# A change to a kernel

A Trainium2 kernel in raw Bass. Each change is traced through the code before it is run; then its result is given, and at the end why.

## The inputs

From the reference program:

~~~python
kernel_name = 'mk_adaln_d1_jaxref_r8_610ca8'
~~~

The reference program's inputs, by name, type and shape:

~~~text
L0_attn_hidden_states: float32 [1, 1024, 512]
L0_attn_scales_q: float32 [4, 4096]
L0_attn_scales_k: float32 [4, 1024]
L0_attn_scales_v: float32 [4, 1024]
L0_attn_scales_o: float32 [32, 512]
L0_attn_qw_q: int32 [512, 4096]
L0_attn_qw_k: int32 [512, 1024]
L0_attn_qw_v: int32 [512, 1024]
L0_attn_qw_o: int32 [4096, 512]
L0_ffn_W_gate: float16 [1792, 512]
L0_ffn_W_up: float16 [1792, 512]
L0_ffn_W_down: float16 [512, 1792]
L0_c: float32 [1, 512]
L0_wmod: float32 [512, 3072]
~~~

## The kernel

This version passes the check below. Parts that the changes do not touch are left out, as marked.

~~~python
from contextlib import ExitStack
import concourse.bass as bass
from concourse import mybir
ALU = mybir.AluOpType
ACT = mybir.ActivationFunctionType
AX = mybir.AxisListType
F32 = mybir.dt.float32
F32R = mybir.dt.float32r
BF16 = mybir.dt.bfloat16
F16 = mybir.dt.float16
I32 = mybir.dt.int32
P = 128
S, H = 1024, 512
NH, NKV, HD = 32, 8, 128
HPG = NH // NKV
M = 1792
KT = H // P
ST = S // P
QB = 512
NB = S // QB
TPB = QB // P
UNITS = NB * HPG
TILES = UNITS * TPB
JOBS = 2 + 2 * HPG
JWK, JWV, JWQ, JWO = 0, 1, 2, 2 + HPG
SCALE = float(HD) ** -0.5
# ... lines 27 to 30 left out
def f32(ap):
    return ap.bitcast(F32)
# ... lines 33 to 35 left out
    def sbuf(self, name, shape, dt=F32):
        return self.ctx.enter_context(self.nc.sbuf_tensor(name, shape, dt))
    def psum(self, name, shape, dt=F32):
        return self.ctx.enter_context(self.nc.psum_tensor(name, shape, dt))
    def sem(self, name):
        return self.ctx.enter_context(self.nc.semaphore(name))
def normalise_phase(nc, tag, x_dram, x_sb, wmod_dram, c_dram, ident, hT_hi, hT_lo):
    ctx = ExitStack()
    with ctx:
        al = Allocator(nc, ctx)
        sbuf, psum, sem = al.sbuf, al.psum, (lambda n: al.sem(tag + n))
# ... lines 47 to 74 left out
        def _(dve):
# ... lines 76 to 95 left out
            dve.tensor_scalar(scale1[:, :], ps_mod[:, KT:2 * KT], 1.0, None, ALU.add).then_inc(mod_copied, 1)
            for n in range(NB * KT):
# ... lines 98 to 100 left out
                dve.tensor_tensor(hT_lo[:, kt, c], z[:, n % 2, :], f32(hT_hi[:, kt, c]),
                                  ALU.subtract).then_inc(lo_done, 1)
        @block.scalar
        def _(act):
            for b in range(NB):
                half = slice(b * TPB, (b + 1) * TPB)
                act.wait_ge(var_done, b + 1)
                act.activation(std[:, half], std[:, half], ACT.Sqrt).then_inc(std_done, 1)
# ... lines 109 to 111 left out
            for n in range(NB * KT):
                b, kt = n // KT, n % KT
# ... lines 114 to 116 left out
                act.activation(z[:, n % 2, :], ps_t[:, n % 2, :], ACT.Identity, bias=mod[:, kt:kt + 1],
                               scale=scale1[:, kt:kt + 1]).then_inc(modulated, 1)
                act.wait_ge(modulated, n + 1)
                act.copy(hT_hi[:, kt, b * QB:(b + 1) * QB], z[:, n % 2, :]).then_inc(hi_done, 1)
        @block.tensor
        def _(pe):
            pe.wait_ge(silu_done, 1)
            for j in range(2 * KT):
                for kt in range(KT):
                    mm = pe.matmul(ps_mod[:, j:j + 1], wmod[:, kt, j * P:(j + 1) * P], c_silu[:, kt:kt + 1],
                                   start=(kt == 0), stop=(kt == KT - 1))
            mm.then_inc(mod_ready, 1)
            for n in range(NB * KT):
                b, kt = n // KT, n % KT
# ... lines 131 to 134 left out
                for t in range(TPB):
                    mm = pe.transpose(ps_t[:, n % 2, t * P:(t + 1) * P], xn[:, b * TPB + t, kt * P:(kt + 1) * P],
                                      ident[:, :])
                mm.then_inc(turned, 1)
def chunks_of(n):
    b, t = n // (HPG * TPB), n % TPB
    first = n if b == 0 else HPG * TPB + 2 * (n - HPG * TPB)
    width = b * TPB + t + 1
    return [(first + k, TPB * k, min(TPB, width - TPB * k)) for k in range(b + 1)]
CHUNKS = HPG * TPB * 3
def attention_phase(nc, hT_hi, hT_lo, acc, ident, identb, maskb, wjobs, sjobs, cos_dram, sin_dram, r_scratch):
    ctx = ExitStack()
    with ctx:
        al = Allocator(nc, ctx)
        sbuf, psum, sem = al.sbuf, al.psum, al.sem
        cosT, sinT = sbuf("cosT", [P, S]), sbuf("sinT", [P, S])
        kT_hi, kT_lo = sbuf("kT_hi", [P, S], F32R), sbuf("kT_lo", [P, S], F32R)
        v_hi, v_lo = sbuf("v_hi", [P, ST, HD], F32R), sbuf("v_lo", [P, ST, HD], F32R)
        wk_hi, wk_lo = sbuf("wk_hi", [P, KT, HD], F32R), sbuf("wk_lo", [P, KT, HD], F32R)
        wv_hi, wv_lo = sbuf("wv_hi", [P, KT, HD], F32R), sbuf("wv_lo", [P, KT, HD], F32R)
        wq_hi = [sbuf(f"wq_hi{h}", [P, KT, HD], F32R) for h in range(HPG)]
        wq_lo = [sbuf(f"wq_lo{h}", [P, KT, HD], F32R) for h in range(HPG)]
        wo_hi = [sbuf(f"wo_hi{h}", [P, H], F32R) for h in range(HPG)]
        wo_lo = [sbuf(f"wo_lo{h}", [P, H], F32R) for h in range(HPG)]
# ... lines 159 to 167 stand in the diff
        r_spread = sbuf("r_spread", [P, 2, QB])
        neg_max = sbuf("neg_max", [P, 2])
        row_sum = sbuf("row_sum", [P, 2, TPB])
        row_recip = sbuf("row_recip", [P, 2, TPB])
# ... lines 172 to 178 stand in the diff
            sem(n) for n in ("k_proj", "k_swapped", "k_cos", "k_sin", "k_roped", "k_hi_done", "k_lo_done"))
        v_proj, v_copied, v_turned, v_hi_done, v_lo_done = (
            sem(n) for n in ("v_proj", "v_copied", "v_turned", "v_hi_done", "v_lo_done"))
        q_proj, q_swapped, q_cos, q_sin, q_roped, q_hi_done, q_lo_done = (
            sem(n) for n in ("q_proj", "q_swapped", "q_cos", "q_sin", "q_roped", "q_hi_done", "q_lo_done"))
        scores_ready, max_ready, probs_ready = sem("scores_ready"), sem("max_ready"), sem("probs_ready")
        turn_ready, turn_hi, turn_lo = sem("turn_ready"), sem("turn_hi"), sem("turn_lo")
        recip_ready, r_stored, r_loaded = sem("recip_ready"), sem("r_stored"), sem("r_loaded")
        ctx_ready, ctx_scaled, ctx_hi_done, ctx_lo_done = (
# ... lines 188 to 204 stand in the diff
            elif k == JWV:
                hi, lo = wv_hi, wv_lo
            elif k < JWO:
                hi, lo = wq_hi[k - JWQ], wq_lo[k - JWQ]
# ... lines 209 to 444 stand in the diff
                out = SCORES[n % 2]
                if t == 0:
# ... lines 447 to 455 stand in the diff
                for c0 in range(0, width, 512):
# ... lines 457 to 471 stand in the diff
                    mm.then_inc(turn_ready, 1)
            def times_v(g, u, side):
# ... lines 474 to 480 stand in the diff
                for j in range(tiles):
                    at = j + TPB * (1 - b)
                    pe.matmul(CTX[:, c], v_hi[:, j, :], pT_hi[:, at, c], start=(j == 0), stop=False)
                    pe.matmul(CTX[:, c], v_hi[:, j, :], pT_lo[:, at, c], start=False, stop=False)
                    mm = pe.matmul(CTX[:, c], v_lo[:, j, :], pT_hi[:, at, c], start=False, stop=(j == tiles - 1))
                if side == 1:
                    mm.then_inc(ctx_ready, 1)
            def project_out(tt, out):
                q = slice(tt * P, (tt + 1) * P)
                for h in range(HPG):
                    pe.matmul(out, ctx_hi[:, h, q], wo_hi[h][:, :], start=(h == 0), stop=False)
# ... lines 492 to 536 stand in the diff
    with ctx:
        al = Allocator(nc, ctx)
        xin = al.sbuf(tag + "xin", [P, ST, H])
        x_loaded, scaled, added = al.sem(tag + "x_loaded"), al.sem(tag + "scaled"), al.sem(tag + "added")
        block = ctx.enter_context(nc.Block())
        @block.sync
        def _(sp):
            sp.dma_start(xin[:, :, :], x_dram.rearrange("(t p) n -> p t n", p=P)).then_inc(x_loaded, 16)
        @block.vector
        def _(dve):
            for i in range(ST):
                dve.tensor_tensor(acc[:, i, :], acc[:, i, :], gate, ALU.mult).then_inc(scaled, 1)
                if i == 0:
                    dve.wait_ge(x_loaded, 16)
                dve.wait_ge(scaled, i + 1)
                dve.tensor_tensor(acc[:, i, :], acc[:, i, :], xin[:, i, :], ALU.add).then_inc(added, 1)
            dve.wait_ge(added, ST)
def gate_phase(nc, gates, wga_dram, wgb_dram, c_dram):
    ctx = ExitStack()
    with ctx:
# ... lines 557 to 561 left out
        loaded, silu_done, ready, step = (al.sem("g_" + n) for n in ("loaded", "silu_done", "ready", "step"))
        block = ctx.enter_context(nc.Block())
        @block.sync
        def _(sp):
            sp.dma_start(c_col[:, :], c_dram).then_inc(loaded, 16)
            for i, w in enumerate((wga_dram, wgb_dram)):
                sp.dma_start(wgate[:, :, i * H:(i + 1) * H], w.rearrange("(t p) n -> p t n", p=P)).then_inc(loaded, 16)
        @block.scalar
        def _(act):
# ... lines 571 to 573 left out
        def _(pe):
            pe.wait_ge(silu_done, 1)
            for i in range(2):
                for kt in range(KT):
                    mm = pe.matmul(ps_g[:, i, :], c_silu[:, kt:kt + 1].to_broadcast([P, P]),
                                   wgate[:, kt, i * H:(i + 1) * H], start=(kt == 0), stop=(kt == KT - 1))
            mm.then_inc(ready, 1)
        @block.vector
        def _(dve):
            dve.wait_ge(ready, 1)
            dve.tensor_scalar(sign[:, :, :], ps_g[:, :, :], 0.0, 2.0, ALU.is_ge, ALU.mult).then_inc(step, 1)
            dve.tensor_scalar(mag[:, :, :], ps_g[:, :, :], -1.0, None, ALU.mult).then_inc(step, 1)
# ... lines 586 to 590 left out
            dve.scalar_tensor_tensor(out=gates[:, :, :], in0=sign[:, :, :], scalar=-1.0, in1=mag[:, :, :],
                                     op0=ALU.add, op1=ALU.mult).then_inc(step, 1)
            dve.wait_ge(step, 5)
def ffn_phase(nc, hT_hi, hT_lo, x, gate, ffn_dram, out_dram):
    ctx = ExitStack()
    with ctx:
        al = Allocator(nc, ctx)
        sbuf, psum, sem = al.sbuf, al.psum, (lambda n: al.sem("ffn_" + n))
# ... lines 599 to 605 left out
        ps = psum("ffn_ps", [P, 8, 512])
# ... lines 607 to 612 left out
        def over_steps(eng, body, first=0, after=None):
# ... lines 614 to 628 left out
            def body(b, i, s):
                if isinstance(i, int):
                    if b == NB - 1:
                        return
                    i_next = 0
                else:
                    i_next = i + 1
                sp.wait_ge(down_cast, b * MT + i * 2 + s + 1)
                sp.dma_start(raw[:, s, :], ffn_dram[i_next * 2 + s]).then_inc(loaded[s], 16)
# ... lines 638 to 645 left out
            def body(b, i, s):
                m = b * MT + i * 2 + s
                act.wait_ge(gate_up, m + 1)
                act.activation(gated[:, s, :], ps[:, 2 * s, :], ACT.Silu).then_inc(silued, 1)
                act.wait_ge(product, m + 1)
                act.copy(mid_hi[s][:, :], mid[:, s, :]).then_inc(hi_done, 1)
# ... lines 652 to 659 left out
            def body(b, i, s):
                m = b * MT + i * 2 + s
                end = isinstance(i, int) and i == PAIRS - 1 and b == NB - 1
                dve.wait_ge(silued, m + 1)
                dve.tensor_tensor(mid[:, s, :], gated[:, s, :], ps[:, 2 * s + 1, :], ALU.mult).then_inc(product, 1)
                if not end:
                    cast_gu(b * PAIRS + i + 2, s)
                if not (end and s == 1):
                    if not (isinstance(m, int) and m == 0):
                        dve.wait_ge(down, m)
                    cast_down(1 - s)
                dve.wait_ge(hi_done, m + 1)
                dve.tensor_tensor(mid_lo[s][:, :], mid[:, s, :], f32(mid_hi[s][:, :]), ALU.subtract).then_inc(lo_done, 1)
# ... lines 673 to 684 left out
        def _(pe):
            def project(b, i, s):
# ... lines 687 to 697 left out
                mm.then_inc(gate_up, 1)
            def project_down(m, s, first=False, last=False):
# ... lines 700 to 704 left out
                mm.then_inc(down, 1)
            def body(b, i, s):
                project(b, i, s)
                m = b * MT + i * 2 + s
                if isinstance(i, int) and i == 0 and s == 0:
                    return
                first = isinstance(i, int) and i == 0
                if first and b:
                    pe.wait_ge(added, b * TPB)
                project_down(m - 1, 1 - s, first=first)
# ... lines 715 to 717 left out
def build(nc, x, wmod, c, wjobs, sjobs, ffn, cos, sin, ident_dram, masks_dram, r_scratch, out):
    ctx = ExitStack()
    with ctx:
        al = Allocator(nc, ctx)
        hT_hi, hT_lo = al.sbuf("hT_hi", [P, KT, S], F32R), al.sbuf("hT_lo", [P, KT, S], F32R)
        acc = al.sbuf("acc", [P, ST, H])
        ident = al.sbuf("ident", [P, P])
        masks = al.sbuf("masks", [P, 2, P], BF16)
        consts_loaded = al.sem("consts_loaded")
        with nc.Block() as block:
            @block.sync
            def _(sp):
                sp.dma_start(ident[:, :], ident_dram).then_inc(consts_loaded, 16)
                sp.dma_start(masks[:, :, :], masks_dram).then_inc(consts_loaded, 16)
                sp.wait_ge(consts_loaded, 32)
# ... lines 733 to 739 left out
def kernel(L0_attn_hidden_states, L0_attn_scales_q, L0_attn_scales_k, L0_attn_scales_v, L0_attn_scales_o,
# ... lines 741 to 747 left out
    def scale_by_head(s, heads):
        return s.reshape(KT, heads, HD).transpose(1, 0, 2).reshape(heads, H)
    def jobs(k, v, q, o):
        return np.ascontiguousarray(np.concatenate(
            [k[:, None], v[:, None], q.reshape(NKV, HPG, *q.shape[1:]), o.reshape(NKV, HPG, *o.shape[1:])], axis=1))
    def array(a):
        return np.asarray(a)
    wjobs = jobs(by_head(array(L0_attn_qw_k), NKV), by_head(array(L0_attn_qw_v), NKV),
                 by_head(array(L0_attn_qw_q), NH), array(L0_attn_qw_o).reshape(NH, HD, H))
    sjobs = jobs(scale_by_head(array(L0_attn_scales_k), NKV), scale_by_head(array(L0_attn_scales_v), NKV),
                 scale_by_head(array(L0_attn_scales_q), NH), array(L0_attn_scales_o))
    def ffn_side(w):
        return w.reshape(MT, P, KT, P).transpose(0, 3, 2, 1).reshape(MT, P, H)
# ... lines 761 to 768 stand in the diff
    masks = np.zeros((P, 2, P), bf16)
    masks[:, 0] = np.eye(P)
    masks[:, 1] = np.triu(np.full((P, P), 1e37), 1)
    arrays = {"x": array(L0_attn_hidden_states)[0], "wmod": array(L0_wmod), "c": np.ascontiguousarray(array(L0_c).reshape(KT, P).T), "wjobs": wjobs,
              "sjobs": sjobs, "ffn": ffn, "cos": cos, "sin": sin, "ident": np.eye(P, dtype=np.float32), "masks": masks}
    nc = bacc.Bacc("TRN2", target_bir_lowering=False, num_devices=1)
    aps = {n: nc.dram_tensor("in_" + n, a.shape, mybir.dt.from_np(a.dtype), kind="ExternalInput").ap()
           for n, a in arrays.items()}
    r_scratch = nc.dram_tensor("r_scratch", (2, QB), F32, kind="Internal").ap()
    out = nc.dram_tensor("out", (S, H), F32, kind="ExternalOutput").ap()
    build(nc, aps["x"], aps["wmod"], aps["c"], aps["wjobs"], aps["sjobs"], aps["ffn"], aps["cos"], aps["sin"],
          aps["ident"], aps["masks"], r_scratch, out)
    r = run_bass_kernel_spmd(nc, [{"in_" + n: a for n, a in arrays.items()}], core_ids=[0])
    return r.results[0]["out"].reshape(1, S, H)
~~~

## The check

Each version is built for the chip and then run in the instruction-level simulator with its race detector on. The run must end, and the outputs must be finite and agree with the reference within bounds. A version can fail by a data race, a semaphore race, a deadlock, NaN or inf, wrong values, a read of memory that it has not written, or a refusal by the build. The simulator fills memory that was never written with NaN and refuses most reads of bytes that still belong to an earlier tile. The race detector takes semaphore waits and drains, with what follows from them, as order. Queue order serves between TensorE's matmuls and transposes, except in the row-tile case below; on another engine it does not order a compute instruction's write after an earlier compute instruction's read, whatever the distance. It also counts as data races, when nothing orders them, two engines on one PSUM bank and 32-partition quadrant, reads included; two matmuls from different row tiles of one tiling mode into one bank and quadrant; and two Pool instructions in which different Q7 cores both read or both write the same 16 partitions, the cores being counted from each operand's start partition. A wait on an engine's compute instruction covers its earlier compute instructions. Most reads of SBUF or PSUM bytes last written under another tensor's name are refused, padding included.

## Change 1, to the kernel above

~~~diff
--- before.py
+++ after.py
@@ -159,9 +159,11 @@
         w_int, w_scale = sbuf("w_int", [P, 2, H], I32), sbuf("w_scale", [P, 2, H])
         w_full = sbuf("w_full", [P, 2, H])
         qT_hi, qT_lo = sbuf("qT_hi", [P, 2, QB], F32R), sbuf("qT_lo", [P, 2, QB], F32R)
-        swapped, roped, sined = sbuf("swapped", [P, QB]), sbuf("roped", [P, QB]), sbuf("sined", [P, QB])
+        swapped, roped = sbuf("swapped", [P, QB]), sbuf("roped", [P, QB])
+        cosed, sined = sbuf("cosed", [P, QB]), sbuf("sined", [P, QB])
         probs = sbuf("probs", [P, 2, S])
         vT = probs[:, 0, :]
+        roped_k = sbuf("roped_k", [P, NB, QB])
         pT_hi, pT_lo = sbuf("pT_hi", [P, ST, QB], F32R), sbuf("pT_lo", [P, ST, QB], F32R)
         ctx_hi, ctx_lo = sbuf("ctx_hi", [P, HPG, QB], F32R), sbuf("ctx_lo", [P, HPG, QB], F32R)
         ctx_full = sbuf("ctx_full", [P, QB])
@@ -172,7 +174,7 @@
         ps = psum("ps", [P, 8, 512])
         SCORES = [ps[:, 0:2, :].rearrange("p a n -> p (a n)"), ps[:, 2:4, :].rearrange("p a n -> p (a n)")]
         TURN, CTX, PROJ = [ps[:, 4, :], ps[:, 5, :]], ps[:, 6, :], ps[:, 7, :]
-        tables_loaded, zeroed = sem("tables_loaded"), sem("zeroed")
+        tables_loaded = sem("tables_loaded")
         w_loaded = [sem("w_loaded0"), sem("w_loaded1")]
         w_dequant, w_hi_done, w_lo_done = sem("w_dequant"), sem("w_hi_done"), sem("w_lo_done")
         k_proj, k_swapped, k_cos, k_sin, k_roped, k_hi_done, k_lo_done = (
@@ -188,17 +190,42 @@
             sem(n) for n in ("ctx_ready", "ctx_scaled", "ctx_hi_done", "ctx_lo_done"))
         out_ready, out_added = sem("out_ready"), sem("out_added")
         block = ctx.enter_context(nc.Block())
-        def over_groups(eng, body, before=None):
-            if before is not None:
-                before()
-            with eng.Fori(0, NKV - 1) as g:
-                body(g, False)
-            body(NKV - 1, True)
-        def jobs_in(u, last):
-            if u < HPG:
-                return [(JWO + u, False)]
-            todo = {HPG: [JWK, JWV], HPG + 1: [JWQ], HPG + 2: [JWQ + 1], HPG + 3: [JWQ + 2, JWQ + 3]}[u]
-            return [] if last else [(k, True) for k in todo]
+        OUT_AT = (HPG + 1, 0)
+        OUT_SLOTS = ((0, 1), (0, 2), (1, 0), (1, 1))
+        def over_groups(eng, body):
+            body(0, True, False)
+            with eng.Fori(1, NKV - 1) as g:
+                body(g, False, False)
+            body(NKV - 1, False, True)
+        JOBS_IN = ([], [], [JWO], [JWO + 1, JWO + 2], [JWO + 3, JWQ], [JWK, JWQ + 1], [JWV, JWQ + 2], [JWQ + 3])
+        AHEAD = JWO
+        def jobs_in(g, u, last):
+            before = sum(len(x) for x in JOBS_IN[:u])
+            jobs = []
+            for i, k in enumerate(JOBS_IN[u]):
+                if k >= JWO:
+                    jobs.append((g, k, AHEAD + g * JOBS + before + i, (before + i) % 2))
+                elif not last:
+                    jobs.append((g + 1, k, AHEAD + g * JOBS + before + i, (before + i) % 2))
+            return jobs
+        def all_jobs(g, last):
+            return [j for u in range(UNITS) for j in jobs_in(g, u, last)]
+        def out_tile(g, u, t, first):
+            for b, start in enumerate(OUT_AT):
+                if (u - start, t) in OUT_SLOTS and not (b == 1 and first):
+                    i = OUT_SLOTS.index((u - start, t))
+                    return b, i, g * ST + i - (TPB if b == 1 else 0)
+            return None
+        def q_quarters(u, t, last):
+            if last and u + 2 >= UNITS:
+                return []
+            if u in OUT_AT:
+                return {3: [0, 1, 2, 3]}.get(t, [])
+            if u - 1 in OUT_AT:
+                return {2: [0, 1], 3: [2, 3]}.get(t, [])
+            return {1: [0], 2: [1, 2], 3: [3]}.get(t, [])
+        def ctx_split_slot(u):
+            return (u + 2, 2) if u == HPG else (u + 2, 0)
         def w_parts(k):
             if k == JWK:
                 hi, lo = wk_hi, wk_lo
@@ -209,236 +236,287 @@
             else:
                 return wo_hi[k - JWO][:, :], wo_lo[k - JWO][:, :]
             return hi[:, :, :].rearrange("p t n -> p (t n)"), lo[:, :, :].rearrange("p t n -> p (t n)")
+        def turned_parts(n, j0, nj):
+            b, t = n // (HPG * TPB), n % TPB
+            at = j0 + TPB * (1 - b)
+            return pT_hi[:, at:at + nj, t * P:(t + 1) * P], pT_lo[:, at:at + nj, t * P:(t + 1) * P]
+        def chunk(bank, nj):
+            return TURN[bank][:, 0:nj * P].rearrange("p (j q) -> p j q", q=P)
+        KEYS, VALUES = [ps[:, 0, :], ps[:, 1, :]], [ps[:, 2, :], ps[:, 3, :]]
+        VTURN = ps[:, 4:6, :].rearrange("p a n -> p (a n)")
         @block.sync
         def _(sp):
-            def load_job(g, k):
-                slot = k % 2
+            def load_job(g, k, slot):
                 sp.dma_start(w_int[:, slot, :], wjobs[g, k]).then_inc(w_loaded[slot], 16)
                 sp.dma_start(w_scale[:, slot, :], sjobs[g, k].partition_broadcast(P)).then_inc(w_loaded[slot], 16)
-            def before():
-                load_job(0, 0)
-                load_job(0, 1)
-                sp.dma_start(cosT[:, :], cos_dram).then_inc(tables_loaded, 16)
-                sp.dma_start(sinT[:, :], sin_dram).then_inc(tables_loaded, 16)
-                for k in range(2, JWO + 2):
-                    sp.wait_ge(w_dequant, k - 1)
-                    load_job(0, k)
-            def spread_recip(g, u):
+            def spread_recip(g, u, loads):
                 sp.wait_ge(recip_ready, g * UNITS + u + 1)
                 sp.dma_start(r_scratch[u % 2].rearrange("(t p) -> p t", p=P), row_recip[:, u % 2, :],
                              allow_slow_non_contiguous=True).then_inc(r_stored, 16)
+                for job in loads:
+                    load_job(*job)
                 sp.wait_ge(r_stored, (g * UNITS + u + 1) * 16)
                 sp.dma_start(r_spread[:, u % 2, :], r_scratch[u % 2].partition_broadcast(P)).then_inc(r_loaded, 16)
-            def body(g, last):
+            for k in range(AHEAD):
+                if k >= 2:
+                    sp.wait_ge(w_dequant, k - 1)
+                load_job(0, k, k % 2)
+                if k == 1:
+                    sp.dma_start(cosT[:, :], cos_dram).then_inc(tables_loaded, 16)
+                    sp.dma_start(sinT[:, :], sin_dram).then_inc(tables_loaded, 16)
+            for g, k, number, slot in all_jobs(0, False)[:2]:
+                sp.wait_ge(w_dequant, number - 1)
+                load_job(g, k, slot)
+            def body(g, first, last):
+                jobs = [(x[0], x[1]) for x in all_jobs(g, last)[2:]]
+                if not last:
+                    jobs += [(g + 1, JWO), (g + 1, JWO + 1)]
                 for u in range(UNITS):
-                    if u:
-                        spread_recip(g, u - 1)
-                    for k, nxt in jobs_in(u, last):
-                        ahead = k + 2 + JOBS * nxt
-                        if last and ahead >= JOBS:
-                            continue
-                        sp.wait_ge(w_dequant, (g + nxt) * JOBS + k + 1)
-                        load_job(g + ahead // JOBS, ahead % JOBS)
-                spread_recip(g, UNITS - 1)
-            over_groups(sp, body, before)
+                    done = jobs_in(g, u, last)
+                    loads = [(*jobs.pop(0), x[3]) for x in done if jobs]
+                    spread_recip(g, u, loads)
+            over_groups(sp, body)
         @block.gpsimd
         def _(pool):
             pool.memset(f32(pT_hi[:, 5, 0:P]), 0.0)
             pool.memset(f32(pT_lo[:, 5, 0:P]), 0.0)
             pool.memset(f32(pT_hi[:, 7, 2 * P:3 * P]), 0.0)
-            pool.memset(f32(pT_lo[:, 7, 2 * P:3 * P]), 0.0).then_inc(zeroed, 1)
+            pool.memset(f32(pT_lo[:, 7, 2 * P:3 * P]), 0.0).then_inc(ctx_lo_done, 1)
+            def w_lo(number, k, slot):
+                hi, lo = w_parts(k)
+                pool.wait_ge(w_hi_done, number + 1)
+                pool.tensor_tensor(lo, w_full[:, slot, :], f32(hi), ALU.subtract).then_inc(w_lo_done, 1)
+            def q_add(unit):
+                pool.wait_ge(q_sin, unit + 1)
+                pool.tensor_tensor(roped[:, :], cosed[:, :], sined[:, :], ALU.add).then_inc(q_roped, 1)
+            def ctx_lo_part(g, u):
+                pool.wait_ge(ctx_hi_done, g * UNITS + u + 1)
+                pool.tensor_tensor(ctx_lo[:, u % HPG, :], ctx_full[:, :], f32(ctx_hi[:, u % HPG, :]),
+                                   ALU.subtract).then_inc(ctx_lo_done, 1)
+            for k in range(AHEAD):
+                w_lo(k, k, k % 2)
+            q_add(0)
+            def body(g, first, last):
+                for u in range(UNITS):
+                    if not (last and u == UNITS - 1):
+                        if not (isinstance(g, int) and g == 0 and u == 0):
+                            pool.wait_ge(q_lo_done, g * UNITS + u + 1)
+                        else:
+                            pool.wait_ge(q_lo_done, 1)
+                        q_add(g * UNITS + u + 1)
+                    for t in (0, 2):
+                        for w in range(UNITS):
+                            if ctx_split_slot(w) == (u, t):
+                                ctx_lo_part(g, w)
+                        if t == 0:
+                            for _, k, number, slot in jobs_in(g, u, last):
+                                w_lo(number, k, slot)
+                ctx_lo_part(g, UNITS - 2)
+                ctx_lo_part(g, UNITS - 1)
+            over_groups(pool, body)
         @block.scalar
         def _(act):
-            def w_hi(count, k):
-                act.wait_ge(w_dequant, count)
-                act.copy(w_parts(k)[0], w_full[:, k % 2, :]).then_inc(w_hi_done, 1)
+            def w_hi(number, k, slot):
+                act.wait_ge(w_dequant, number + 1)
+                act.copy(w_parts(k)[0], w_full[:, slot, :]).then_inc(w_hi_done, 1)
             def swap_halves(src):
                 act.copy(swapped[0:64, :], src[64:128, :])
                 return act.copy(swapped[64:128, :], src[0:64, :])
-            def q_hi(g, u):
-                act.wait_ge(q_roped, g * UNITS + u + 1)
+            def q_swap(unit, src):
+                act.wait_ge(q_proj, unit + 1)
+                swap_halves(src).then_inc(q_swapped, 1)
+            def q_hi(unit, u):
+                act.wait_ge(q_roped, unit + 1)
                 act.copy(qT_hi[:, u % 2, :], roped[:, :]).then_inc(q_hi_done, 1)
-            def q_swap(g, u, src):
-                act.wait_ge(q_proj, g * UNITS + u + 1)
-                swap_halves(src).then_inc(q_swapped, 1)
             def turn(g, n):
                 for c, j0, nj in chunks_of(n):
-                    b, t = n // (HPG * TPB), n % TPB
-                    j0 += TPB * (1 - b)
                     act.wait_ge(turn_ready, g * CHUNKS + c + 1)
-                    act.copy(pT_hi[:, j0:j0 + nj, t * P:(t + 1) * P],
-                             TURN[c % 2][:, 0:nj * P].rearrange("p (j q) -> p j q", q=P)).then_inc(turn_hi, 1)
-            def ctx_part(g, u):
+                    act.copy(turned_parts(n, j0, nj)[0], chunk(c % 2, nj)).then_inc(turn_hi, 1)
+            def ctx_hi_part(g, u):
                 act.wait_ge(ctx_scaled, g * UNITS + u + 1)
+                if u == HPG:
+                    act.wait_ge(out_ready, g * ST + TPB)
                 act.copy(ctx_hi[:, u % HPG, :], ctx_full[:, :]).then_inc(ctx_hi_done, 1)
-            def before():
-                for k in range(JWO):
-                    w_hi(k + 1, k)
-            def body(g, last):
-                for half in range(NB):
-                    act.wait_ge(k_proj, g * NB + half + 1)
-                    if half:
-                        act.wait_ge(k_sin, g * NB + half)
-                    swap_halves(TURN[half]).then_inc(k_swapped, 1)
-                    act.wait_ge(v_proj, g * NB + half + 1)
-                    act.copy(vT[:, half * QB:(half + 1) * QB], (CTX, PROJ)[half]).then_inc(v_copied, 1)
-                    act.wait_ge(k_roped, g * NB + half + 1)
-                    act.copy(kT_hi[:, half * QB:(half + 1) * QB], roped[:, :]).then_inc(k_hi_done, 1)
-                q_swap(g, 0, SCORES[0][:, 0:QB])
+            def k_swap(g, half):
+                act.wait_ge(k_proj, g * NB + half + 1)
+                if half:
+                    act.wait_ge(k_sin, g * NB + half)
+                swap_halves(KEYS[half]).then_inc(k_swapped, 1)
+            def k_hi(g, half):
+                act.wait_ge(k_roped, g * NB + half + 1)
+                act.copy(kT_hi[:, half * QB:(half + 1) * QB], roped_k[:, half, :]).then_inc(k_hi_done, 1)
+            def v_copy(g, half):
+                act.wait_ge(v_proj, g * NB + half + 1)
+                act.copy(vT[:, half * QB:(half + 1) * QB], VALUES[half]).then_inc(v_copied, 1)
+            def v_hi_part(g):
                 act.wait_ge(v_turned, g + 1)
-                act.copy(v_hi[:, :, :].rearrange("p t d -> p (t d)"), SCORES[1]).then_inc(v_hi_done, 1)
-                q_hi(g, 0)
+                act.copy(v_hi[:, :, :].rearrange("p t d -> p (t d)"), VTURN).then_inc(v_hi_done, 1)
+            for k in range(AHEAD):
+                w_hi(k, k, k % 2)
+            k_swap(0, 0)
+            k_hi(0, 0)
+            k_swap(0, 1)
+            k_hi(0, 1)
+            v_copy(0, 0)
+            v_copy(0, 1)
+            q_swap(0, CTX)
+            v_hi_part(0)
+            q_hi(0, 0)
+            def body(g, first, last):
                 for n in range(TILES):
                     u, t = n // TPB, n % TPB
-                    b = u // HPG
-                    width = (b * TPB + t + 1) * P
-                    jobs = jobs_in(u, last)
+                    width = (u // HPG * TPB + t + 1) * P
                     act.wait_ge(max_ready, g * TILES + n + 1)
                     act.activation(probs[:, n % 2, 0:width], SCORES[n % 2][:, 0:width], ACT.Exp,
                                    bias=neg_max[:, n % 2:n % 2 + 1], scale=-1.0,
                                    accum_out=row_sum[:, u % 2, t:t + 1]).then_inc(probs_ready, 1)
+                    more = not (last and u == UNITS - 1)
+                    if t == 0 and more:
+                        q_swap(g * UNITS + u + 1, PROJ)
+                    for w in range(UNITS):
+                        if ctx_split_slot(w) == (u, t):
+                            ctx_hi_part(g, w)
+                    if t == 1 and more:
+                        q_hi(g * UNITS + u + 1, u + 1)
+                    jobs = jobs_in(g, u, last)
+                    if 2 <= t < 2 + len(jobs):
+                        _, k, number, slot = jobs[t - 2]
+                        w_hi(number, k, slot)
                     if n:
                         turn(g, n - 1)
-                    if t == 1 and u + 1 < UNITS:
-                        q_swap(g, u + 1, PROJ)
-                    if t == 2 and u + 1 < UNITS:
-                        q_hi(g, u + 1)
-                    if t == 3 and u:
-                        ctx_part(g, u - 1)
-                    if 1 <= t <= len(jobs):
-                        k, nxt = jobs[t - 1]
-                        w_hi((g + nxt) * JOBS + k + 1, k)
+                ctx_hi_part(g, UNITS - 2)
+                if not last:
+                    k_swap(g + 1, 0)
+                    k_swap(g + 1, 1)
+                    k_hi(g + 1, 0)
+                    k_hi(g + 1, 1)
                 turn(g, TILES - 1)
-                ctx_part(g, UNITS - 1)
-            over_groups(act, body, before)
+                if not last:
+                    v_copy(g + 1, 0)
+                    v_copy(g + 1, 1)
+                ctx_hi_part(g, UNITS - 1)
+                if not last:
+                    v_hi_part(g + 1)
+            over_groups(act, body)
         @block.vector
         def _(dve):
-            def dequant(g, k):
-                slot = k % 2
-                dve.wait_ge(w_loaded[slot], (g * (JOBS // 2) + k // 2 + 1) * 32)
-                if not (isinstance(g, int) and g == 0 and k < 2):
-                    dve.wait_ge(w_lo_done, g * JOBS + k - 1)
+            def dequant(g, k, number, slot, count):
+                dve.wait_ge(w_loaded[slot], count * 32)
+                if not (isinstance(number, int) and number < 2):
+                    dve.wait_ge(w_lo_done, number - 1)
                 dve.scalar_tensor_tensor(out=w_full[:, slot, :], in0=w_int[:, slot, :], scalar=-ZERO,
                                          in1=w_scale[:, slot, :], op0=ALU.add, op1=ALU.mult).then_inc(w_dequant, 1)
-            def w_lo(count, k):
-                hi, lo = w_parts(k)
-                dve.wait_ge(w_hi_done, count)
-                dve.tensor_tensor(lo, w_full[:, k % 2, :], f32(hi), ALU.subtract).then_inc(w_lo_done, 1)
-            def rope(src, cols, factor, i, swap_done, cos_done, sin_done, rope_done, roped_read):
-                c = slice(cols * QB, (cols + 1) * QB)
-                dve.wait_ge(roped_read[0], roped_read[1])
-                dve.wait_ge(swap_done, i)
-                dve.scalar_tensor_tensor(out=roped[:, :], in0=src, scalar=factor, in1=cosT[:, c],
-                                         op0=ALU.mult, op1=ALU.mult).then_inc(cos_done, 1)
-                dve.scalar_tensor_tensor(out=sined[:, :], in0=swapped[:, :], scalar=factor, in1=sinT[:, c],
-                                         op0=ALU.mult, op1=ALU.mult).then_inc(sin_done, 1)
-                dve.wait_ge(sin_done, i)
-                dve.wait_ge(cos_done, i)
-                dve.tensor_tensor(roped[:, :], roped[:, :], sined[:, :], ALU.add).then_inc(rope_done, 1)
-            def q_rope(g, u, src):
-                dve.wait_ge(q_proj, g * UNITS + u + 1)
-                done = (q_lo_done, g * UNITS + u) if u else (k_lo_done, (g + 1) * NB)
-                rope(src, u // HPG, -SCALE, g * UNITS + u + 1, q_swapped, q_cos, q_sin, q_roped, done)
-            def q_lo(g, u):
-                dve.wait_ge(q_hi_done, g * UNITS + u + 1)
+            def q_rope(unit, u, src, first=False):
+                c = slice(u // HPG * QB, (u // HPG + 1) * QB)
+                dve.wait_ge(q_swapped, unit + 1)
+                if not first:
+                    dve.wait_ge(q_roped, unit)
+                dve.scalar_tensor_tensor(out=cosed[:, :], in0=src, scalar=-SCALE, in1=cosT[:, c],
+                                         op0=ALU.mult, op1=ALU.mult).then_inc(q_cos, 1)
+                dve.scalar_tensor_tensor(out=sined[:, :], in0=swapped[:, :], scalar=-SCALE, in1=sinT[:, c],
+                                         op0=ALU.mult, op1=ALU.mult).then_inc(q_sin, 1)
+            def q_lo_part(unit, u):
+                dve.wait_ge(q_hi_done, unit + 1)
                 dve.tensor_tensor(qT_lo[:, u % 2, :], roped[:, :], f32(qT_hi[:, u % 2, :]),
                                   ALU.subtract).then_inc(q_lo_done, 1)
+            def k_rope(g, half):
+                c = slice(half * QB, (half + 1) * QB)
+                i = g * NB + half + 1
+                dve.wait_ge(k_swapped, i)
+                dve.tensor_tensor(roped_k[:, half, :], KEYS[half], cosT[:, c], ALU.mult).then_inc(k_cos, 1)
+                if not isinstance(g, int) or g:
+                    dve.wait_ge(q_roped, g * UNITS + 1)
+                dve.tensor_tensor(sined[:, :], swapped[:, :], sinT[:, c], ALU.mult).then_inc(k_sin, 1)
+                dve.wait_ge(k_cos, i)
+                dve.wait_ge(k_sin, i)
+                dve.tensor_tensor(roped_k[:, half, :], roped_k[:, half, :], sined[:, :], ALU.add).then_inc(k_roped, 1)
+                dve.wait_ge(k_roped, i)
+            def k_lo_part(g, half):
+                c = slice(half * QB, (half + 1) * QB)
+                dve.wait_ge(k_hi_done, g * NB + half + 1)
+                dve.tensor_tensor(kT_lo[:, c], roped_k[:, half, :], f32(kT_hi[:, c]), ALU.subtract).then_inc(k_lo_done, 1)
+            def v_lo_part(g):
+                dve.wait_ge(v_hi_done, g + 1)
+                dve.tensor_tensor(v_lo[:, :, :].rearrange("p t d -> p (t d)"), VTURN,
+                                  f32(v_hi[:, :, :].rearrange("p t d -> p (t d)")), ALU.subtract).then_inc(v_lo_done, 1)
             def turn(g, n):
                 for c, j0, nj in chunks_of(n):
-                    b, t = n // (HPG * TPB), n % TPB
-                    j0 += TPB * (1 - b)
+                    hi, lo = turned_parts(n, j0, nj)
                     dve.wait_ge(turn_hi, g * CHUNKS + c + 1)
-                    dve.tensor_tensor(pT_lo[:, j0:j0 + nj, t * P:(t + 1) * P],
-                                      TURN[c % 2][:, 0:nj * P].rearrange("p (j q) -> p j q", q=P),
-                                      f32(pT_hi[:, j0:j0 + nj, t * P:(t + 1) * P]), ALU.subtract)\
-                        .then_inc(turn_lo, 1)
+                    dve.tensor_tensor(lo, chunk(c % 2, nj), f32(hi), ALU.subtract).then_inc(turn_lo, 1)
             def recip(g, u):
                 dve.wait_ge(probs_ready, g * TILES + (u + 1) * TPB)
                 dve.reciprocal(row_recip[:, u % 2, :], row_sum[:, u % 2, :]).then_inc(recip_ready, 1)
             def ctx_scale(g, u):
                 dve.wait_ge(ctx_ready, g * UNITS + u + 1)
                 dve.wait_ge(r_loaded, (g * UNITS + u + 1) * 16)
+                dve.wait_ge(ctx_lo_done, g * UNITS + u + 1)
                 dve.tensor_tensor(ctx_full[:, :], CTX, r_spread[:, u % 2, :], ALU.mult).then_inc(ctx_scaled, 1)
-            def ctx_part(g, u):
-                dve.wait_ge(ctx_hi_done, g * UNITS + u + 1)
-                dve.tensor_tensor(ctx_lo[:, u % HPG, :], ctx_full[:, :], f32(ctx_hi[:, u % HPG, :]),
-                                  ALU.subtract).then_inc(ctx_lo_done, 1)
-            def out_add(g, i, src):
-                dve.wait_ge(out_ready, g * ST + i + 1)
-                dve.tensor_tensor(acc[:, i, :], src, acc[:, i, :], ALU.add).then_inc(out_added, 1)
-            def before():
-                dve.memset(acc[:, :, :], 0.0).then_inc(out_added, 1)
-                dve.wait_ge(out_added, 1)
-                dequant(0, 0)
-                for k in range(JWO):
-                    if k + 1 < JWO:
-                        dequant(0, k + 1)
-                    w_lo(k + 1, k)
-                dve.wait_ge(tables_loaded, 32)
-            def body(g, last):
-                for half in range(NB):
-                    dve.wait_ge(k_proj, g * NB + half + 1)
-                    if half:
-                        done = (k_lo_done, g * NB + half)
-                    else:
-                        done = (w_lo_done, g * JOBS + JWO)
-                    rope(TURN[half], half, 1.0, g * NB + half + 1, k_swapped, k_cos, k_sin, k_roped, done)
-                    dve.wait_ge(k_hi_done, g * NB + half + 1)
-                    c = slice(half * QB, (half + 1) * QB)
-                    dve.tensor_tensor(kT_lo[:, c], roped[:, :], f32(kT_hi[:, c]), ALU.subtract).then_inc(k_lo_done, 1)
-                q_rope(g, 0, SCORES[0][:, 0:QB])
-                dve.wait_ge(v_hi_done, g + 1)
-                dve.tensor_tensor(v_lo[:, :, :].rearrange("p t d -> p (t d)"), SCORES[1],
-                                  f32(v_hi[:, :, :].rearrange("p t d -> p (t d)")),
-                                  ALU.subtract).then_inc(v_lo_done, 1)
-                q_lo(g, 0)
+            def out_add(number, tile, src):
+                dve.wait_ge(out_ready, number + 1)
+                dve.tensor_tensor(acc[:, tile, :], src, acc[:, tile, :], ALU.add).then_inc(out_added, 1)
+            dve.memset(acc[:, :, :], 0.0).then_inc(out_added, 1)
+            dve.wait_ge(out_added, 1)
+            for k in range(AHEAD):
+                dequant(0, k, k, k % 2, k // 2 + 1)
+            dve.wait_ge(tables_loaded, 32)
+            for half in range(NB):
+                k_rope(0, half)
+                k_lo_part(0, half)
+            q_rope(0, 0, CTX, first=True)
+            v_lo_part(0)
+            q_lo_part(0, 0)
+            def body(g, first, last):
+                pending = None
                 for n in range(TILES):
                     u, t = n // TPB, n % TPB
-                    b = u // HPG
-                    width = (b * TPB + t + 1) * P
-                    jobs = jobs_in(u, last)
+                    width = (u // HPG * TPB + t + 1) * P
+                    more = not (last and u == UNITS - 1)
+                    if t == 0 and u:
+                        recip(g, u - 1)
                     dve.wait_ge(scores_ready, g * TILES + n + 1)
                     dve.tensor_reduce(neg_max[:, n % 2:n % 2 + 1], SCORES[n % 2][:, 0:width], AX.X,
                                       ALU.min).then_inc(max_ready, 1)
+                    if pending is not None:
+                        b, i, number = pending
+                        out_add(number, b * TPB + i, PROJ)
+                    pending = out_tile(g, u, t, first)
+                    if t == 0 and more:
+                        q_rope(g * UNITS + u + 1, (u + 1) % UNITS, PROJ)
+                    if t == 2 and more:
+                        q_lo_part(g * UNITS + u + 1, u + 1)
+                    jobs = jobs_in(g, u, last)
+                    if 1 <= t < 1 + len(jobs):
+                        gj, k, number, slot = jobs[t - 1]
+                        before = sum(len(x) for x in JOBS_IN[:u]) + t - 1
+                        dequant(gj, k, number, slot, AHEAD // 2 + g * (JOBS // 2) + before // 2 + 1)
+                    if t == 3 and u:
+                        ctx_scale(g, u - 1)
                     if n:
                         turn(g, n - 1)
-                    if t == 0 and u:
-                        recip(g, u - 1)
-                    if u == HPG + 1 and t == 0:
-                        for i in range(TPB):
-                            out_add(g, i, (CTX, PROJ)[i % 2])
-                    if t == 1 and u + 1 < UNITS:
-                        q_rope(g, u + 1, PROJ)
-                    if t == 2 and u + 1 < UNITS:
-                        q_lo(g, u + 1)
-                    if t == 2 and u:
-                        ctx_scale(g, u - 1)
-                    if t == 3 and u:
-                        ctx_part(g, u - 1)
-                    if t < len(jobs):
-                        dequant(g + jobs[t][1], jobs[t][0])
-                    if 2 <= t < 2 + len(jobs):
-                        k, nxt = jobs[t - 2]
-                        w_lo((g + nxt) * JOBS + k + 1, k)
+                recip(g, UNITS - 1)
+                if not last:
+                    k_rope(g + 1, 0)
+                    k_rope(g + 1, 1)
+                    k_lo_part(g + 1, 0)
+                    k_lo_part(g + 1, 1)
                 turn(g, TILES - 1)
-                recip(g, UNITS - 1)
                 ctx_scale(g, UNITS - 1)
-                ctx_part(g, UNITS - 1)
-                for i in range(TPB):
-                    out_add(g, TPB + i, ps[:, i, :])
-            over_groups(dve, body, before)
+                if not last:
+                    v_lo_part(g + 1)
+                else:
+                    for i in range(TPB):
+                        out_add(NKV * ST - TPB + i, TPB + i, ps[:, i, :])
+            over_groups(dve, body)
         @block.tensor
         def _(pe):
-            def projected(out, w_hi, w_lo, b):
+            def projected(out, w_hi, w_lo, b, tiles=range(KT)):
                 c = slice(b * QB, (b + 1) * QB)
-                for kt in range(KT):
+                for kt in tiles:
                     pe.matmul(out, w_hi[:, kt, :], hT_hi[:, kt, c], start=(kt == 0), stop=False)
                     pe.matmul(out, w_hi[:, kt, :], hT_lo[:, kt, c], start=False, stop=False)
                     mm = pe.matmul(out, w_lo[:, kt, :], hT_hi[:, kt, c], start=False, stop=(kt == KT - 1))
                 return mm
-            def project_q(g, u, out):
-                h = u % HPG
-                projected(out, wq_hi[h], wq_lo[h], u // HPG).then_inc(q_proj, 1)
             def scores(g, n):
                 u, t = n // TPB, n % TPB
                 i = (u // HPG) * TPB + t
@@ -447,9 +525,7 @@
                     pe.wait_ge(q_lo_done, g * UNITS + u + 1)
                 if n == 0:
                     pe.wait_ge(k_lo_done, (g + 1) * NB)
-                elif n == 1:
-                    pe.wait_ge(v_lo_done, g + 1)
-                else:
+                elif n >= 2:
                     pe.wait_ge(probs_ready, g * TILES + n - 1)
                 width = (i + 1) * P
                 q = slice(t * P, (t + 1) * P)
@@ -457,15 +533,15 @@
                     c = slice(c0, c0 + max(NSMALL, min(512, width - c0)))
                     pe.matmul(out[:, c], qT_hi[:, u % 2, q], kT_hi[:, c], start=True, stop=False)
                     pe.matmul(out[:, c], qT_hi[:, u % 2, q], kT_lo[:, c], start=False, stop=False)
-                    diagonal = c0 + 512 >= width
-                    mm = pe.matmul(out[:, c], qT_lo[:, u % 2, q], kT_hi[:, c], start=False, stop=not diagonal)
-                mm = pe.matmul(out[:, i * P:(i + 1) * P], identb[:, :], maskb[:, :], start=False, stop=True)
-                mm.then_inc(scores_ready, 1)
+                    pe.matmul(out[:, c], qT_lo[:, u % 2, q], kT_hi[:, c], start=False, stop=(c0 + 512 < width))
+                pe.matmul(out[:, i * P:(i + 1) * P], identb, maskb, start=False, stop=True).then_inc(scores_ready, 1)
             def turn(g, n):
                 pe.wait_ge(probs_ready, g * TILES + n + 1)
                 for c, j0, nj in chunks_of(n):
                     if c >= 2:
                         pe.wait_ge(turn_lo, g * CHUNKS + c - 1)
+                    else:
+                        pe.wait_ge(v_lo_done, g + 1)
                     for j in range(nj):
                         mm = pe.transpose(TURN[c % 2][:, j * P:(j + 1) * P],
                                           probs[:, n % 2, (j0 + j) * P:(j0 + j + 1) * P], ident[:, :])
@@ -474,7 +550,7 @@
                 b = u // HPG
                 last_chunk = chunks_of(u * TPB + 2 * side + 1)[-1][0]
                 pe.wait_ge(turn_lo, g * CHUNKS + last_chunk + 1)
-                if side == 0 and u:
+                if side == 0 and not (isinstance(g, int) and g == 0 and u == 0):
                     pe.wait_ge(ctx_scaled, g * UNITS + u)
                 c = slice(side * 2 * P, (side + 1) * 2 * P)
                 tiles = b * TPB + 2 * side + 2
@@ -492,45 +568,81 @@
                     pe.matmul(out, ctx_hi[:, h, q], wo_lo[h][:, :], start=False, stop=False)
                     mm = pe.matmul(out, ctx_lo[:, h, q], wo_hi[h][:, :], start=False, stop=(h == HPG - 1))
                 mm.then_inc(out_ready, 1)
-            def body(g, last):
-                pe.wait_ge(w_lo_done, g * JOBS + JWO)
+            def keys(g):
                 for half in range(NB):
-                    projected(TURN[half], wk_hi, wk_lo, half).then_inc(k_proj, 1)
+                    projected(KEYS[half], wk_hi, wk_lo, half).then_inc(k_proj, 1)
+            def values(g):
                 for half in range(NB):
-                    projected((CTX, PROJ)[half], wv_hi, wv_lo, half).then_inc(v_proj, 1)
-                pe.wait_ge(out_added, g * ST + 1)
-                project_q(g, 0, SCORES[0][:, 0:QB])
+                    projected(VALUES[half], wv_hi, wv_lo, half).then_inc(v_proj, 1)
+            def turn_values(g):
                 pe.wait_ge(v_copied, (g + 1) * NB)
                 for j in range(ST):
-                    mm = pe.transpose(SCORES[1][:, j * P:(j + 1) * P], vT[:, j * P:(j + 1) * P], ident[:, :])
+                    mm = pe.transpose(VTURN[:, j * P:(j + 1) * P], vT[:, j * P:(j + 1) * P], ident[:, :])
                 mm.then_inc(v_turned, 1)
-                scores(g, 0)
+            pe.wait_ge(ctx_lo_done, 1)
+            pe.wait_ge(w_lo_done, 1)
+            keys(0)
+            pe.wait_ge(w_lo_done, 2)
+            values(0)
+            pe.wait_ge(w_lo_done, 3)
+            projected(CTX, wq_hi[0], wq_lo[0], 0).then_inc(q_proj, 1)
+            pe.wait_ge(w_lo_done, 4)
+            projected(PROJ, wq_hi[1], wq_lo[1], 0).then_inc(q_proj, 1)
+            turn_values(0)
+            pe.wait_ge(w_lo_done, AHEAD)
+            scores(0, 0)
+            def body(g, first, last):
                 for n in range(TILES):
                     u, t = n // TPB, n % TPB
                     if n + 1 < TILES:
                         scores(g, n + 1)
-                    if u == HPG and t == 3:
-                        pe.wait_ge(ctx_lo_done, g * UNITS + HPG)
-                        project_out(0, CTX)
-                        project_out(1, PROJ)
-                    if u == HPG + 1 and t == 0:
-                        pe.wait_ge(out_added, g * ST + 2)
-                        project_out(2, CTX)
-                        pe.wait_ge(out_added, g * ST + 3)
-                        project_out(3, PROJ)
-                    if t == 0 and u + 1 < UNITS:
-                        if u == HPG + 1:
-                            pe.wait_ge(out_added, g * ST + 1 + TPB)
-                        project_q(g, u + 1, PROJ)
+                    elif not last:
+                        pe.wait_ge(probs_ready, g * TILES + n)
+                        keys(g + 1)
                     if u and t < 2:
                         times_v(g, u - 1, t)
+                    tile = out_tile(g, u, t, first)
+                    if tile is not None:
+                        b, i, number = tile
+                        if i == 0:
+                            pe.wait_ge(ctx_lo_done, 1 + (g * UNITS + HPG if b == 0 else g * UNITS))
+                            pe.wait_ge(q_cos, g * UNITS + u + 2)
+                        elif i == 2:
+                            pe.wait_ge(q_cos, g * UNITS + u + 2)
+                        else:
+                            pe.wait_ge(out_added, 1 + number)
+                        project_out(i, PROJ)
+                    quarters = q_quarters(u, t, last)
+                    if quarters:
+                        if quarters[0] == 0:
+                            w = (u + 2) % UNITS
+                            behind = [x for x in range(u * TPB, n) if out_tile(g, x // TPB, x % TPB, first)]
+                            if behind:
+                                x = behind[-1]
+                                pe.wait_ge(out_added, 2 + out_tile(g, x // TPB, x % TPB, first)[2])
+                            else:
+                                pe.wait_ge(q_cos, g * UNITS + u + 2)
+                            if u + 2 >= UNITS:
+                                k = JWQ + w % HPG
+                                number = [x[2] for x in all_jobs(g, last) if x[1] == k][0]
+                                pe.wait_ge(w_lo_done, number + 1)
+                        mm = projected(PROJ, wq_hi[w % HPG], wq_lo[w % HPG], w // HPG, quarters)
+                        if quarters[-1] == KT - 1:
+                            mm.then_inc(q_proj, 1)
                     turn(g, n)
+                if not last:
+                    pe.wait_ge(probs_ready, (g + 1) * TILES)
+                    values(g + 1)
                 times_v(g, UNITS - 1, 0)
                 times_v(g, UNITS - 1, 1)
-                pe.wait_ge(ctx_lo_done, (g + 1) * UNITS)
-                for i in range(TPB):
-                    project_out(i, ps[:, i, :])
-            pe.wait_ge(zeroed, 1)
+                if not last:
+                    pe.wait_ge(turn_lo, (g + 1) * CHUNKS)
+                    turn_values(g + 1)
+                    scores(g + 1, 0)
+                else:
+                    pe.wait_ge(ctx_lo_done, 1 + NKV * UNITS)
+                    for i in range(TPB):
+                        project_out(i, ps[:, i, :])
             over_groups(pe, body)
 def residual_phase(nc, tag, acc, gate, x_dram):
     ctx = ExitStack()
@@ -761,8 +873,8 @@
     ffn = np.ascontiguousarray(np.concatenate(
         [ffn_side(array(L0_ffn_W_gate)), ffn_side(array(L0_ffn_W_up)),
          array(L0_ffn_W_down).T.reshape(MT, P, H)], axis=2))
-    inv_freq = (np.float32(1.0) / np.float32(10000.0) ** (np.arange(0, HD, 2, dtype=np.float32) / np.float32(HD)))
-    angle = np.arange(S, dtype=np.float32)[:, None] * inv_freq.astype(np.float32)
+    inv_freq = np.float32(1.0) / (10000.0 ** (np.arange(0, HD, 2) / HD)).astype(np.float32)
+    angle = (np.arange(S, dtype=np.float32)[:, None] * inv_freq).astype(np.float64)
     cos = np.ascontiguousarray(np.concatenate([np.cos(angle), np.cos(angle)], axis=1).T.astype(np.float32))
     sin = np.ascontiguousarray(np.concatenate([-np.sin(angle), np.sin(angle)], axis=1).T.astype(np.float32))
     bf16 = mybir.dt.np(BF16)
~~~

### Trace

1. Hunks in order.
   - Buffers: `cosed` (2 KiB) and `roped_k` (4 KiB) are added.
   - Semaphore `zeroed` is dropped, and `ctx_lo_done` takes its increment.
   - Helpers: first group peeled, `JOBS_IN`, `out_tile`, `q_quarters`, `ctx_split_slot`. Banks are renamed KEYS 0-1, VALUES 2-3, VTURN 4-5.
   - SP: loads move into `spread_recip`.
   - Pool: takes `w_lo`, `q_add` and the ctx low part, in a loop of its own.
   - ACT, DVE, PE: reordered, with the next group's keys and values computed at the body's end.
   - Host: the cos/sin precision route.

2. Space, in KiB: hT 32, acc 16, ident and masks 1, tables 8, kT 8, v 8, wk and wv 8, wq 16, wo 16, w_int/w_scale/w_full 12, qT 8, swapped/roped/cosed/sined 8, probs 8, roped_k 4, pT 32, ctx_hi/lo 16, ctx_full 2, r_spread 4. The sum is 207 KiB = 211968 bytes, plus 72 bytes of small tiles. The Trainium skill's SBUF page gives about 208 KiB usable, so about 800 bytes remain. Where `gates` is allocated is left out; live here, its 4 KiB would overflow. That line is unseen and no refusal can be rested on it.

3. Job numbering. Per group `JOBS_IN` holds 0,0,1,2,2,2,2,1 = 10 = JOBS, so number = 6+10g+index and slot = index%2. `dequant` waits `AHEAD // 2 + g * (JOBS // 2) + before // 2 + 1`, which is number//2+1 loads per slot. In the last group only indices 0..3 survive, still consecutive.

4. Is a load in `spread_recip` issued with no `w_dequant` wait? SP waits `recip_ready` for unit u. DVE issues that recip at (u+1, 0), after unit u's dequants at t=1,2, and a wait covers that engine's earlier instructions. At u=7 recip follows the loop. `w_full` is guarded by `dve.wait_ge(w_lo_done, number - 1)`.

5. Weights overwritten too soon? wq0 reloads at u=4, and its last use (unit 4) is projected at u=2. wq1 to wq3 keep the same distance. `wo` reloads from (2,2), and block 1's last output is at (1,1); ACT's `max_ready` there follows scores that PE issued after it, and PE matmuls complete in order.

6. Are new weights ready? At u=6 PE waits for index 4 (JWQ), at u=7 for index 6, which covers JWK at 5, so `keys(g + 1)` is safe. JWV is index 7, and `values` waits only `probs_ready`. ACT's exp 31 follows `q_hi` at (7,1), which waited `q_roped` for the next unit 0. Pool issues that add in u=7 after `w_lo` of 7 and 8. The chain covers JWV. Index 9 is covered by Pool's later `ctx_lo_done`, which PE waits for at (0,1).

7. PROJ (bank 7). At u=5, q_rope of unit 6 gives `q_cos` 8g+7, the value PE awaits (8g+5+2) before tile 0 at t=1. Tile 1 at t=2 waits `out_added` 1+8g+1, which with the memset means tile 0 is added. The quarters at t=3 wait 2+8g+1. At (6,0) tile 2 waits `q_cos` 8g+8, unit 7. `q_rope` itself waits `q_swapped`, so q_cos covers ACT's read too. Tile 3 follows at (6,1), quarters at (6,2). No foreign write splits an accumulation in this bank.

8. Other banks.
   - `keys(g + 1)` waits exp 30, freeing banks 0-1; `values` waits exp 31, freeing 2-3.
   - `turn_values` waits `turn_lo` (g+1)*48 before banks 4-5, and the next chunks 0 and 1 wait `v_lo_done`.
   - Scores 1 lost its `v_lo_done` wait, but bank 2-3 readers are ACT's `v_copy`, and PE waited `v_copied` earlier in its stream. Scores 0 waits `k_lo_done`, behind both KEYS readers.
   - CTX first holds unit 0's q; `q_lo_done` precedes `times_v`.

9. DVE/Pool/ACT shared buffers. `cosed` and `sined` are rewritten after `dve.wait_ge(q_roped, unit)`. For keys, `sined` waits `q_roped` 8(g+1)+1 and `k_roped`. Pool rewrites `roped` after `q_lo_done`. Does `roped_k`, read by DVE in `k_lo_part`, get rewritten by queue order alone? PE waits `k_lo_done`, and DVE then waits `scores_ready`: ordered. `swapped` is rewritten by ACT only after DVE's `max_ready` or `k_sin`.
   `probs[:, 0]` as vT is written after ACT's `turn(31)`, which waited for PE's transposes.

10. ctx buffers. `ctx_lo_done` starts at 1 from the memset, so `g * UNITS + u + 1` means unit u-1 split: `ctx_full` is free. Unit 4's high part waits `out_ready` 8g+4, which counts block 0's four tiles (8g before them). The next group's unit 0 split at (2,0) follows output (1,1).

11. Cycle around unit 6? Pool places `w_lo` 7 and 8 before `ctx_lo_part(4)`. DVE at (6,3) waits for the latter in `ctx_scale(5)`. ACT's w_hi 8 is at (6,3), needing `max_ready` there, which DVE issues before `ctx_scale`, and dequant 8 at (6,2). That resolves. The group end: DVE k_rope 0,1, k_lo, turn 31, ctx_scale 7; ACT ctx_hi 6, swaps, k_hi, turn 31, v_copy, ctx_hi 7; PE keys, turn 31, values, times_v, turn_values. Each wait points to something already issuable.

12. acc and the tail. Tile numbers run 0..3, then 4..7 in the next group, and 60..63 at the end, each tile once per group. Re-adding to a tile is ordered by PE's `out_added` waits through q_proj. Final outputs use banks 0-3 after `ctx_lo_done` 65.
   r_scratch, row_recip and r_spread alternate, and `ctx_scale(u)` awaits `r_loaded` before recip(u+2).

13. Operands and host. Pool's new operations touch only SBUF. DVE's take one PSUM input. `identb`/`maskb` without slices must already be access patterns, as a caller line left out would show. `int + g` appears in the FFN's `b * MT + i * 2 + s`. The cos/sin change alters rounding only.

14. No fault is met. The riskiest access is `values(g + 1)` reading `wv_lo` with no direct wait, closed by ACT's `act.wait_ge(q_roped, unit + 1)` before exp 31. What remains open is the tight SBUF space. The forecast is a pass.

Verdict before the run: it passes the check (chance of passing: 77 in 100).

### Result

The version passed the check.

## Why change 1 passed

A near version failed with a data race:

~~~text
RaceCondition: Single-core race (core 0)
WRITE(probs) without proper synchronization with prior op READ(probs) which is PE instruction #823, but this WRITE is only synchronized with PE instructions through #807.
Prior Instruction I-3950 :  PE Matmult wait:S[turn_lo]>=45 out=[dt.float32@ps_set+2048:[[4096, 128], [1, 128]]] in=[dt.float32@ident_set:[[128, 128], [1, 128]], dt.float32@probs_set+1024:[[2048, 128], [1, 128]]] start_tensor_calc=True stop_tensor_calc=True is_transpose=True tile_size=(128, 128) tile_position=(0, 0) 
[cut]
~~~

From that version to this one:

~~~diff
--- before.py
+++ after.py
@@ -164,6 +164,5 @@
         probs = sbuf("probs", [P, 2, S])
         vT = probs[:, 0, :]
-        roped_k = probs[:, 1, :].rearrange("p (a n) -> p a n", a=NB)
-        sined_k = sbuf("sined_k", [P, QB])
+        roped_k = sbuf("roped_k", [P, NB, QB])
         pT_hi, pT_lo = sbuf("pT_hi", [P, ST, QB], F32R), sbuf("pT_lo", [P, ST, QB], F32R)
         ctx_hi, ctx_lo = sbuf("ctx_hi", [P, HPG, QB], F32R), sbuf("ctx_lo", [P, HPG, QB], F32R)
@@ -426,8 +425,10 @@
                 dve.wait_ge(k_swapped, i)
                 dve.tensor_tensor(roped_k[:, half, :], KEYS[half], cosT[:, c], ALU.mult).then_inc(k_cos, 1)
-                dve.tensor_tensor(sined_k[:, :], swapped[:, :], sinT[:, c], ALU.mult).then_inc(k_sin, 1)
+                if not isinstance(g, int) or g:
+                    dve.wait_ge(q_roped, g * UNITS + 1)
+                dve.tensor_tensor(sined[:, :], swapped[:, :], sinT[:, c], ALU.mult).then_inc(k_sin, 1)
                 dve.wait_ge(k_cos, i)
                 dve.wait_ge(k_sin, i)
-                dve.tensor_tensor(roped_k[:, half, :], roped_k[:, half, :], sined_k[:, :], ALU.add).then_inc(k_roped, 1)
+                dve.tensor_tensor(roped_k[:, half, :], roped_k[:, half, :], sined[:, :], ALU.add).then_inc(k_roped, 1)
                 dve.wait_ge(k_roped, i)
             def k_lo_part(g, half):
~~~

The change computes the next group's keys before the current group's last transposes are done. DVE runs `k_rope(g + 1, 0)` and `k_rope(g + 1, 1)` ahead of `turn(g, TILES - 1)`. Their wait, `k_swapped`, leads back through ACT to `keys(g + 1)`, which PE issues before `turn(g, 31)`.

Tile 31 uses probability slot 1. `roped_k = sbuf("roped_k", [P, NB, QB])` keeps the key writes out of it.

The near version placed `roped_k` in `probs[:, 1, :]`. Its message names a PE transpose reading `probs_set+1024`, which is slot 1, with `wait:S[turn_lo]>=45` and output at bank 4. In group 0 that is chunk 46, the first of tile 31, since 46 - 1 = 45. The printed part omits the writer. Of the lines that differ, only the one that moves `roped_k` takes a write out of `probs`, so the writer is one of DVE's writes into `roped_k`, the first of which is the `k_cos` multiply. The message supplies the rule: that write was synchronised with PE only through #807, and the read is #823.

The passing version also drops `sined_k`, so `sined` is shared with Pool's `q_add`. `dve.wait_ge(q_roped, g * UNITS + 1)` protects it: with g+1 passed in, it awaits the next group's first `q_add`, the last Pool read before the key write. What happens without that wait was not run.

On a chip. No chip run of this version is shown, and a pass in the simulator leaves that open.

The trace in hindsight. Step 9 decided it: it closes `sined` with `q_roped` 8(g+1)+1 and orders the rewriting of `roped_k`. It did not ask why `roped_k` needs its own bytes; step 14 picked `wv_lo` as the riskiest access instead, and its chain holds.

Step 9 is false in "`swapped` is rewritten by ACT only after DVE's `max_ready` or `k_sin`". `q_swap(0, CTX)` has neither wait for the second half; the `k_roped` wait of 2 in `k_hi(0, 1)` orders it.

The recounts of 207 KiB plus 72 bytes, 48 chunks and 65 for `ctx_lo_done` hold. Step 2 (`gates`) and step 13 (`identb`, `maskb`) rested on left-out lines; the pass settles that the build accepts both.

To carry over. When a change moves the next iteration's work ahead of the current one's tail, check each scratch view for bytes that the tail still reads, and follow the writer's waits to see whether they reach those reads.
